# A change to a kernel

A Trainium2 kernel in raw Bass. Each change is traced through the code before it is run; then its result is given, and at the end why.

## The inputs

From the reference program:

~~~python
kernel_name = 'mk_xattn_seq_d4_seqx_r8_592f67'
~~~

The reference program's inputs, by name, type and shape:

~~~text
x: float32 [32, 64, 256]
ctx_2048: float32 [32, 64, 256]
mask_BxS2_ik0: int32 [32, 64]
mask_BxS2_bf1: bool [32, 64]
L0_xattn_ln1_scale: float32 [256]
L0_xattn_ln1_offset: float32 [256]
L0_xattn_wq1: float32 [256, 2048]
L0_xattn_bq1: float32 [2048]
L0_xattn_wk1: float32 [256, 2048]
L0_xattn_bk1: float32 [2048]
L0_xattn_wv1: float32 [256, 2048]
L0_xattn_bv1: float32 [2048]
L0_xattn_wo1: float32 [2048, 256]
L0_xattn_bo1: float32 [256]
L0_xattn_bias_k1: float32 [1, 1, 16, 128]
L0_xattn_bias_v1: float32 [1, 1, 16, 128]
L0_xattn_ln2_scale: float32 [256]
L0_xattn_ln2_offset: float32 [256]
L0_xattn_wq2: float32 [256, 2048]
L0_xattn_bq2: float32 [2048]
L0_xattn_wk2: float32 [256, 2048]
L0_xattn_bk2: float32 [2048]
L0_xattn_wv2: float32 [256, 2048]
L0_xattn_bv2: float32 [2048]
L0_xattn_wo2: float32 [2048, 256]
L0_xattn_bo2: float32 [256]
L0_xattn_bias_k2: float32 [1, 1, 16, 128]
L0_xattn_bias_v2: float32 [1, 1, 16, 128]
L0_xattn_ln_mlp_scale: float32 [256]
L0_xattn_ln_mlp_offset: float32 [256]
L0_xattn_w_fc1: float32 [256, 1024]
L0_xattn_b_fc1: float32 [1024]
L0_xattn_w_fc2: float32 [1024, 256]
L0_xattn_b_fc2: float32 [256]
L1_xattn_q_w: float32 [256, 256]
L1_xattn_q_b: float32 [256]
L1_xattn_kv_w: float32 [256, 512]
L1_xattn_kv_b: float32 [512]
L1_xattn_out_w: float32 [256, 256]
L1_xattn_out_b: float32 [256]
L1_xattn_postnorm_w: float32 [256]
L1_xattn_mlp_w1: float32 [256, 1024]
L1_xattn_mlp_b1: float32 [1024]
L1_xattn_mlp_w2: float32 [1024, 256]
L1_xattn_mlp_b2: float32 [256]
L2_xattn_ln1_w: float32 [256]
L2_xattn_ln1_b: float32 [256]
L2_xattn_q_w: float32 [256, 256]
L2_xattn_q_b: float32 [256]
L2_xattn_k_w: float32 [256, 256]
L2_xattn_k_b: float32 [256]
L2_xattn_v_w: float32 [256, 256]
L2_xattn_v_b: float32 [256]
L2_xattn_cproj_w: float32 [256, 256]
L2_xattn_cproj_b: float32 [256]
L2_xattn_ln2_w: float32 [256]
L2_xattn_ln2_b: float32 [256]
L2_xattn_fc_w: float32 [256, 1024]
L2_xattn_fc_b: float32 [1024]
L2_xattn_proj_w: float32 [1024, 256]
L2_xattn_proj_b: float32 [256]
L3_xattn_Wg: float32 [32, 64]
L3_xattn_bg: float32 [32]
L3_xattn_Wtheta: float32 [32, 64]
L3_xattn_btheta: float32 [32]
L3_xattn_Wphi: float32 [32, 64]
L3_xattn_bphi: float32 [32]
L3_xattn_Wz: float32 [64, 32]
L3_xattn_bz: float32 [64]
L3_xattn_gamma: float32 [64]
L3_xattn_beta: float32 [64]
~~~

## The kernel

This version passes the check below. Parts that the changes do not touch are left out, as marked.

~~~python
import math
from contextlib import ExitStack
import numpy as np
import concourse.bass as bass
from concourse import mybir
from concourse.alu_op_type import AluOpType as ALU
F32 = mybir.dt.float32
F32R = mybir.dt.float32r
I32 = mybir.dt.int32
U8 = mybir.dt.uint8
BF16 = mybir.dt.bfloat16
ACT = mybir.ActivationFunctionType
AX = mybir.AxisListType
P = 128
NB, SEQ, D = 32, 64, 256
TOK = NB * SEQ
TILES = TOK // P
KT = D // P
FF = 4 * D
FT = FF // P
CH = 512
NCH = TOK // CH
TPC = CH // P
# ... lines 24 to 27 left out
NHP = H0 // 2
UPP = 2 * NCH
UNITS = NHP * UPP
# ... lines 31 to 48 left out
ROWS = ("bo1", "bo2", "b_fc2", "out_b", "mlp_b2", "cproj_b", "proj_b", "l1v", "l2v", "bg")
# ... lines 50 to 52 left out
    def done(self, ins):
        ins.then_inc(self.sem, 1)
    def wait(self, eng, n):
        eng.wait_ge(self.sem, n + (self.base + 1))
# ... lines 57 to 63 left out
def build(nc, wpack, ctxT, ctx_tok, x_in, mask1, mask2, cols_in, rows_in, vb_in, out, spill):
    ctx = ExitStack()
    with ctx:
        def sb(name, cols, dt=F32):
            return ctx.enter_context(nc.sbuf_tensor(name, [P, cols], dt))
        def semaphore(name):
# ... lines 70 to 83 left out
        def each(t, k):
            return t.rearrange("p (a n) -> p a n", a=1).to_broadcast([P, k, t.shape[1]])
        x_sb = cut(sb("x_sb", TILES * D)[:, :], TILES)
# ... lines 87 to 92 left out
        rows = cut(sb("rows", len(ROWS) * D)[:, :], len(ROWS))
# ... lines 94 to 98 left out
        def carve(tensor, sizes):
            at, got = 0, []
# ... lines 101 to 108 left out
        def row(name):
            return rows[:, ROWS.index(name), :]
        ident = col("ident", 0, P)
        s_cols, s_rows, s_ctx, s_raw, s_vb, s_mask, s_spill, s_back, s_out = (
            semaphore("s_" + s) for s in "cols rows ctx raw vb mask spill back out".split())
        s_x = [semaphore(f"s_x{c}") for c in range(NCH)]
# ... lines 115 to 153 left out
        def split_act(e, n, b, nth, pair):
            e.wait_ge(s_raw, n * 16 + 16)
            w_used.wait(e, n - 2)
            if pair:
                e.activation(hbias[b], raw[:, PACK:PCOLS], ACT.Copy)
            for k in range(F_PIECES):
                a = slice(k * PACK // F_PIECES, (k + 1) * PACK // F_PIECES)
                f_hi.done(e.activation(W[b][0][:, a], raw[:, a], ACT.Copy))
        def split_dve(e, n, b, nth, pair=False):
            if pair:
                pair_bias(e, n, b)
            w_lo.wait(e, n - 1)
            for k in range(F_PIECES):
                a = slice(k * PACK // F_PIECES, (k + 1) * PACK // F_PIECES)
                f_hi.wait(e, nth * F_PIECES + k)
                ins = e.tensor_tensor(W[b][1][:, a], raw[:, a], W[b][0][:, a].bitcast(F32), ALU.subtract)
            w_lo.done(ins)
        @on("sp")
        def _(e):
            e.dma_start(cols[:, :], cols_in[:, :]).then_inc(s_cols, 16)
            x_tiles = x_in.rearrange("(t p) d -> p t d", p=P)
            for c in range(NCH):
                tiles = slice(c * TPC, (c + 1) * TPC)
                e.dma_start(x_sb[:, tiles, :], x_tiles[:, tiles, :]).then_inc(s_x[c], 16)
# ... lines 178 to 182 left out
            e.dma_start(rows.rearrange("p r d -> p (r d)"), rows_in[:].partition_broadcast(P)).then_inc(s_rows, 16)
            with e.Fori(1, NPAIR) as n:
                w_lo.wait(e, n - 1)
                e.dma_start(raw[:, :], wpack[bass.ds(n, 1), :, :].rearrange("a p n -> (a p) n")).then_inc(s_raw, 16)
                v_diff.wait(e, n - 1)
                e.dma_start(vraw, vb_in[bass.ds(n, 1), :].rearrange("a d -> (a d)").partition_broadcast(P)).then_inc(s_vb, 16)
            with e.Fori(NPAIR, NPACK) as n:
                w_lo.wait(e, n - 1)
                e.dma_start(raw[:, :], wpack[bass.ds(n, 1), :, :].rearrange("a p n -> (a p) n")).then_inc(s_raw, 16)
# ... lines 192 to 197 left out
        def context_dve(e):
            for k in range(KT):
                c_hi.wait(e, k)
                c_lo.done(e.tensor_tensor(cT[1][:, k, :], ctxraw[:, k, :], cT[0][:, k, :].bitcast(F32), ALU.subtract))
        N = dict(zip("st ag var sq r1 r2 r3 r4 x lo".split(),
# ... lines 203 to 205 left out
        N |= zip(["ev", "hi"], stages("act", 2, "n_ev n_hi"))
        tn, xn = carve(norm_arena, [KT * CH, TPC * D])
        tn, xn = cut(tn, KT), cut(xn, TPC)
        st6 = cut(small[:, 0:TPC * 6], TPC)
        mv = cut(small[:, 32:32 + TPC * 2], TPC)
        vare, r0, ra, rb, rc, rstd, minus_half = (small[:, 40 + 4 * i:44 + 4 * i] for i in range(7))
        (s_small,) = (s.phase(1) for s in stages("", 0, "s_small"))
        (x_plus,) = stages("pool", 2, "x_plus")
        class Norm:
            def __init__(self, kind, eps, affine, times=1, row=None):
                self.kind, self.eps, self.affine = kind, float(eps), affine
                names = "x T ev hi lo".split()
                if kind != "none":
                    names += "st ag var pow r1 r2 r3 r4".split()
                if kind == "rms":
                    names.append("sq")
                self.s = {k: N[k].phase(times * NCH * (KT if k in ("ev", "hi", "lo") else 1)) for k in names}
                self.row = row
                self.x_plus = x_plus.phase(times * NCH) if row is not None or times > 1 else None
            def split(self, e, c, l=0):
                self.s["lo"].wait(e, l * (NCH * KT) + c * KT + (KT - 1))
            def dve(self, e, c, l=0):
                self.dve_stats(e, c, l)
                self.dve_x(e, c, l)
            def dve_stats(self, e, c, l=0):
                s, kind, g = self.s, self.kind, l * NCH + c
                if kind != "none":
                    s["x"].wait(e, g - 1)
                    settled(e)
                    for j in range(TPC):
                        ins = e.bn_stats(st6[:, j, :], x_sb[:, bass.ds(c * TPC + j, 1), :].rearrange("p a d -> p (a d)"))
                    s["st"].done(ins)
                    s["st"].wait(e, g)
                    settled(e)
                    for j in range(TPC):
                        ins = e.bn_aggr(mv[:, j, :], st6[:, j, :])
                    s["ag"].done(ins)
                    s["ag"].wait(e, g)
                    if kind == "rms":
                        s["sq"].done(e.tensor_tensor(ra, mv[:, :, 0], mv[:, :, 0], ALU.mult))
                        s["sq"].wait(e, g)
                        s["var"].done(e.scalar_tensor_tensor(vare, ra, self.eps, mv[:, :, 1], ALU.add, ALU.add))
                    else:
                        s["var"].done(e.tensor_scalar(vare, mv[:, :, 1], self.eps, None, ALU.add))
            def dve_x(self, e, c, l=0):
                s, kind, g = self.s, self.kind, l * NCH + c
                if kind != "none":
                    s["var"].wait(e, g)
                    s["pow"].wait(e, g)
                    s["r1"].done(e.tensor_tensor(ra, r0, r0, ALU.mult))
                    s["r1"].wait(e, g)
                    s["r2"].done(e.tensor_tensor(rb, ra, vare, ALU.mult))
                    s["r2"].wait(e, g)
                    s["r3"].done(e.tensor_scalar(rc, rb, -0.5, 1.5, ALU.mult, ALU.add))
                    s["r3"].wait(e, g)
                    s["r4"].done(e.tensor_tensor(rstd, r0, rc, ALU.mult))
                    s["r4"].wait(e, g)
                s["T"].wait(e, g - 1)
                settled(e)
                for j in range(TPC):
                    xt = x_sb[:, bass.ds(c * TPC + j, 1), :].rearrange("p a d -> p (a d)")
                    if kind == "layer":
                        ins = e.tensor_scalar(xn[:, j, :], xt, mv[:, j, 0:1], rstd[:, j:j + 1], ALU.subtract, ALU.mult)
                    elif kind == "rms":
                        ins = e.tensor_scalar(xn[:, j, :], xt, rstd[:, j:j + 1], None, ALU.mult)
                    else:
                        ins = e.tensor_copy(xn[:, j, :], xt)
                s["x"].done(ins)
            def dve_lo(self, e, c, l=0):
                for k in range(KT):
                    self.s["hi"].wait(e, (l * NCH + c) * KT + k)
                    self.s["lo"].done(e.tensor_tensor(hT[1][:, k, bass.ds(c * CH, CH)], tn[:, k, :],
                                                      hT[0][:, k, bass.ds(c * CH, CH)].bitcast(F32), ALU.subtract))
            def pool(self, e, c, row=None, l=0):
                g = l * NCH + c
                if self.kind != "none":
                    self.s["var"].wait(e, g)
                    self.s["pow"].done(e.tensor_tensor(r0, vare, minus_half, ALU.pow))
                if row is not None:
                    self.s["x"].wait(e, g)
                    settled(e)
                    xs = x_sb[:, bass.ds(c * TPC, TPC), :]
                    self.x_plus.done(e.tensor_tensor(xs, xs, each(row, TPC), ALU.add))
            def pe(self, e, c, banks, l=0):
                g = l * NCH + c
                self.s["x"].wait(e, g)
                self.s["ev"].wait(e, g * KT - 1)
                for k in range(KT):
                    for j in range(TPC):
                        ins = e.transpose(ps[:, banks[k], j * P:(j + 1) * P], xn[:, j, k * P:(k + 1) * P], ident)
                self.s["T"].done(ins)
            def act(self, e, c, banks, l=0):
                for part in range(2 * KT):
                    self.act_part(e, c, banks, part, l)
            def act_part(self, e, c, banks, part, l=0):
                s, g, k = self.s, l * NCH + c, part % KT
                if part < KT:
                    s["T"].wait(e, g)
                    s["lo"].wait(e, g * KT - 1)
                    settled(e)
                    s["ev"].done(e.activation(tn[:, k, :], ps[:, banks[k], :], ACT.Identity,
                                              bias=self.affine(l, KT + k), scale=self.affine(l, k)))
                else:
                    s["ev"].wait(e, g * KT + k)
                    s["hi"].done(e.activation(hT[0][:, k, bass.ds(c * CH, CH)], tn[:, k, :], ACT.Copy))
        def static_affine(name):
            return lambda l, j: col(name, j)
        got = carve(arena, [CH] * 2 + [BPC * KEYS0] * 2 + [TPC * D] * 2 + [TPC * KEYS0] * 2 + [TPC * P] * 2)
        qs, ks, vs, sm, pts = got[0:2], *([cut(g, k) for g in got[a:a + 2]] for a, k in ((2, BPC), (4, TPC), (6, TPC), (8, TPC)))
        oT = [[split_arena[:, (2 * b + i) * CH:(2 * b + i + 1) * CH] for i in range(2)] for b in range(4)]
        amax, asum, arec = ([small[:, 80 + 16 * i + 8 * b:84 + 16 * i + 8 * b] for b in range(2)] for i in range(3))
        A = {k: s.phase(2 * UNITS) for k, s in zip(
            "kb q k V qe ke ve S mx sub exp sum rec nrm T pt O oh ol wo acc".split(),
            stages("", 0, "a_kb a_q a_k a_V a_qe a_ke a_ve a_S a_mx a_sub a_exp a_sum a_rec a_nrm a_T a_pt a_O a_oh a_ol a_wo a_acc"))}
# ... lines 320 to 326 stand in the diff
            def __init__(self, t, i, l):
                self.t, self.i, self.l = t, i, l
            def live(self, d):
                return self.i is not None or 0 <= self.t + d < UNITS
            def wait(self, e, name, d=0):
                if self.i is None and self.t + d < 0:
                    return
                n = self.l * UNITS + (self.t + d)
                A[name].wait(e, n if self.i is None else self.i * (2 * UPP) + n)
            def wait_pack(self, e, w):
                n = self.l * NHP + w
                w_lo.wait(e, n if self.i is None else self.i * 2 + n)
        def pe_step(e, z):
            t = z.t
            if z.live(0):
# ... lines 342 to 344 left out
                z.wait(e, "kb")
                z.wait(e, "sub", -2)
                for n in range(BPC):
                    h = n % 2 * SEQ
# ... lines 349 to 364 stand in the diff
                        a = off + k * D + hd * DH0
                        ins = split3(e, ps[:, bank, :], [x[:, a:a + DH0] for x in W[w % 2]],
                                     [x[:, k, c * CH:(c + 1) * CH] for x in src], k == 0, k == KT - 1)
                    A[name].done(ins)
            if z.live(-1):
# ... lines 370 to 375 stand in the diff
                A["T"].done(ins)
            if z.live(1):
                u = t + 1
                w, c, hf = u // UPP, u % UPP // 2, u % 2
                z.wait(e, "ve")
                for j in range(2):
                    a = (c * TPC + hf * 2 + j) * P
# ... lines 383 to 385 left out
                                     j == 0 and k == 0, k == KT - 1)
                A["V"].done(ins)
            if z.live(-1):
                u = t - 1
# ... lines 390 to 397 stand in the diff
                A["O"].done(ins)
            if z.live(-3):
# ... lines 400 to 405 stand in the diff
                        ins = split3(e, ps[:, BW, j * D:(j + 1) * D], [x[:, a:a + P] for x in oT[(v // 2 * 2 + hd) % 4]],
                                     [x[:, (6 + hd) * D:(7 + hd) * D] for x in W[v // UPP % 2]],
                                     j == 0 and hd == 0, hd == 1)
                A["wo"].done(ins)
            if z.live(-4) and (t - 4) % UPP == UPP - 1:
                z.wait(e, "wo", -4)
# ... lines 412 to 417 stand in the diff
            if z.live(1):
                u = t + 1
                b = u % 2
                if u % UPP == 0:
                    z.wait_pack(e, u // UPP)
                z.wait(e, "S", -1)
                z.wait(e, "q", 1)
                A["qe"].done(e.activation(qs[b], ps[:, BQ, :], ACT.Identity, bias=head_col(u, 0)))
                z.wait(e, "k", 1)
                A["ke"].done(e.activation(ks[b][:, :, 0:SEQ], cut(ps[:, BK, :], BPC), ACT.Identity, bias=head_col(u, 1)))
            if z.live(-1):
                u = t - 1
                z.wait(e, "T", -1)
                z.wait(e, "O", -3)
                src = cut(ps[0:SEQ, BT, :], TPC)
                e.activation(pts[u % 2][0:SEQ, :, 0:SEQ], src[:, :, 0:SEQ], ACT.Copy)
                A["pt"].done(e.activation(pts[u % 2][SEQ:P, :, SEQ:P], src[:, :, SEQ:P], ACT.Copy))
# ... lines 435 to 440 stand in the diff
                u = t + 1
                if u % UPP == 0:
                    z.wait_pack(e, u // UPP)
                z.wait(e, "S", -1)
                A["kb"].done(e.tensor_copy(ks[u % 2][:, :, SEQ:KEYS0], each(head_col(u, 2), BPC)))
            if z.live(0):
                b = t % 2
                s3 = cut(ps[:, BS[b], 0:TPC * KEYS0], TPC)
                z.wait(e, "S")
                A["mx"].done(e.tensor_reduce(amax[b], s3, axis=AX.X, op=ALU.max))
                z.wait(e, "mx")
                z.wait(e, "T", -2)
                A["sub"].done(e.tensor_tensor(sm[b], s3, many(amax[b], KEYS0), ALU.subtract))
            if z.live(-4):
                v = t - 4
                z.wait(e, "wo", -4)
                if z.i is None and v == 0:
                    norm0.x_plus.wait(e, z.l * NCH + (NCH - 1))
                xs = x_sb[:, v % UPP * 2:v % UPP * 2 + 2, :]
                z.wait(e, "acc", -5)
                A["acc"].done(e.tensor_tensor(xs, cut(ps[:, BW, :], 2), xs, ALU.add))
            if z.live(0):
                b = t % 2
                z.wait(e, "exp")
                A["sum"].done(e.tensor_reduce(asum[b], sm[b], axis=AX.X, op=ALU.add))
                z.wait(e, "sum")
                A["rec"].done(e.reciprocal(arec[b], asum[b]))
                z.wait(e, "rec")
                A["nrm"].done(e.tensor_tensor(sm[b][:, :, 0:SEQ], sm[b][:, :, 0:SEQ], many(arec[b], SEQ), ALU.mult))
            if z.live(1):
# ... lines 471 to 474 left out
                A["ve"].done(e.tensor_tensor(vs[u // 2 % 2][:, 2 * hf:2 * hf + 2, :], cut(ps[:, BV, :], 2),
                                             each(vdiff[u // UPP % 2], 2), ALU.add))
            if z.live(-1):
                u = t - 1
                z.wait(e, "oh", -1)
                A["ol"].done(e.scalar_tensor_tensor(oT[u % 4][1], ps[:, BO, :], head_col(u, 3),
                                                    oT[u % 4][0].bitcast(F32), ALU.add, ALU.subtract))
        def run_units(e, step, l, head, tail):
            lead, turn, drain = 5, 2 * UPP, 4
            trips = (UNITS - 1 - lead) // turn
            for t in range(-1, lead):
                step(e, Step(t, None, l))
                head(e, t)
            with e.Fori(0, trips) as i:
                for t in range(lead, lead + turn):
                    step(e, Step(t, i, l))
            for t in range(lead + trips * turn, UNITS + drain):
                step(e, Step(t, None, l))
                tail(e, t - (UNITS - UPP))
        @on("dve")
        def _(e):
# ... lines 496 to 583 stand in the diff
            def run(e):
                chunk(e, 0, True, False)
                with e.Fori(1, NCH - 1) as c:
                    chunk(e, c, False, False)
                chunk(e, NCH - 1, False, True)
            return run
        M = dict(zip("W1 W2".split(), stages("pe", 2, "m_W1 m_W2")))
        M |= zip("gel gh".split(), stages("act", 2, "m_gel m_gh"))
        M |= zip("gl res".split(), stages("dve", 2, "m_gl m_res"))
# ... lines 593 to 596 left out
        def mlp(which, func, norm, nxt, out_row, residual, before, seam):
            s = {k: v.phase(NCH * (1 if k == "res" else FT)) for k, v in M.items()}
            xr, x0 = (r_plus.phase(NCH), 0) if residual is not None else (norm.x_plus, 2 * NCH if which == 0 else 0)
            l = 2 if which == 0 else 0
            pack = (2 * NHP, 2 * NHP + 3, 2 * NHP + 6)[which]
            w1, w2 = [cut(w, KT) for w in W[pack % 2]], [cut(w, FT) for w in W[(pack + 1) % 2]]
            base = x_sb if residual is None else residual
            nth = None if seam is None else next(FAST)
            banks = (6, 7)
            def behind(c, first):
                return (norm, NCH - 1) if first else (nxt, c - 1)
# ... lines 608 to 614 stand in the diff
                    s["W2"].wait(e, g - 2)
                    s["gl"].done(e.tensor_tensor(gsp[f % 2][1], gelu[:, f % 2, :], gsp[f % 2][0].bitcast(F32), ALU.subtract))
                    n, m = behind(c, first)
# ... lines 618 to 625 stand in the diff
                xr.wait(e, c + x0)
                rt = base[:, bass.ds(c * TPC, TPC), :]
                s["res"].done(e.tensor_tensor(x_sb[:, bass.ds(c * TPC, TPC), :],
                                              ps[:, 2:4, :].rearrange("p b (t d) -> p (b t) d", d=D), rt, ALU.add))
                if last and seam is not None:
                    split_dve(e, seam, seam % 2, nth)
            @by_chunks
# ... lines 633 to 638 stand in the diff
                    s["gl"].wait(e, g - 2)
                    s["gel"].done(e.activation(gelu[:, f % 2, :], ps[:, f % 2, :], func, bias=col(f"fb{which}", f)))
                    s["gel"].wait(e, g)
                    s["W2"].wait(e, g - 2)
                    s["gh"].done(e.activation(gsp[f % 2][0], gelu[:, f % 2, :], ACT.Copy))
                    n, m = behind(c, first)
                    if n is not None and f >= 4:
                        n.act_part(e, m, banks, f - 4, l if first else 0)
                if last and seam is not None:
# ... lines 648 to 660 stand in the diff
                    ins = split3(e, ps[:, f % 2, :], [w[:, k, f * P:(f + 1) * P] for w in w1],
                                 [x[:, k, bass.ds(c * CH, CH)] for x in hT], k == 0, k == KT - 1)
                s["W1"].done(ins)
            @by_chunks
            def pe(e, c, first, last):
                if first:
                    before["pe"](e)
# ... lines 668 to 673 stand in the diff
                    elif not last:
                        norm.split(e, c + 1, l)
                        up(e, c + 1, 0)
                    if first and f == 0:
                        w_lo.wait(e, pack + 1)
                    s["gl"].wait(e, c * FT + f)
                    if f == 0:
                        s["res"].wait(e, c - 1)
                    for j in range(TPC):
                        ins = split3(e, ps[:, 2 + j // 2, j % 2 * D:(j % 2 + 1) * D],
                                     [g[:, j * P:(j + 1) * P] for g in gsp[f % 2]],
                                     [w[:, f, :] for w in w2], f == 0 and j % 2 == 0, f == FT - 1)
                    s["W2"].done(ins)
                    if f == 3:
                        n, m = behind(c, first)
                        if n is not None:
                            n.pe(e, m, banks, l if first else 0)
                    if last and f == FT - 2:
                        s["W1"].wait(e, NCH * FT - 1)
                        e.sem_inc(w_used.sem, 1)
# ... lines 694 to 702 left out
        H = dict(zip("pj S T PV out".split(), stages("pe", 2, "h_pj h_S h_T h_PV h_out")))
        H |= zip("c ea exp pt ah".split(), stages("act", 2, "h_c h_ea h_exp h_pt h_ah"))
        H |= zip("cl ev m mx neg rec a1 a2 al res".split(),
# ... lines 706 to 708 left out
        G = H1 // 2
        PW = 2 * DH1
        def narrow(layer, nk, norm, nxt, qb, kb, vb, out_row, mask, before):
            own = nk > SEQ
            nsrc = nk // SEQ
            pack = 2 * NHP + 2 + 3 * (layer - 1)
# ... lines 715 to 723 left out
            banks = (4, 5)
            per = {"pj": NPJ, "ea": NQK, "ev": NV, "c": 1, "cl": 1, "ah": 1, "al": 1, "out": 2, "res": 2}
            s = {k: v.phase(NCH * per.get(k, BPC)) for k, v in H.items()}
            xr = r_plus.phase(NCH) if out_row else norm.x_plus
# ... lines 728 to 730 left out
            mraw, qz, v_sb, pt, aT, tmp, maskb, kT = carve(
# ... lines 732 to 736 left out
            v_sb, pt, aT, tmp = cut(v_sb, vt), cut(pt, G), cut(aT, KT), cut(tmp, KT)
# ... lines 738 to 740 left out
            at = 2048 - KT * CH if not own else 0
            asp = [cut(split_arena[:, 2048 * i + at:2048 * i + at + KT * CH], KT) for i in range(2)]
            def kv_parts(i, c):
                for k in range(KT):
                    dst = cut(kv[i][:, k, :], BPC)
                    yield dst[:, :, 0:SEQ], cut(cT[i][:, k, bass.ds(c * CH, CH)], BPC)
                    if own:
                        yield dst[:, :, SEQ:nk], cut(hT[i][:, k, bass.ds(c * CH, CH)], BPC)
            def kv_free(e, c):
# ... lines 750 to 752 left out
                norm.split(e, c)
# ... lines 754 to 765 left out
            def behind(c, first):
                return (norm, NCH - 1) if first else (nxt, c - 1)
            def project(e, c, i):
                bank = ps[:, bank_of[i], :]
                if i < 4:
                    s["m"].wait(e, c * BPC - 1)
                    if i == 0:
                        norm.split(e, c)
                elif i < NQK:
# ... lines 775 to 777 left out
                if i < NQK:
# ... lines 779 to 781 left out
                    for k in range(KT):
                        ins = split3(e, bank, [w[:, w0 + k * D + m * P:w0 + k * D + (m + 1) * P] for w in wb],
                                     [x[:, k, bass.ds(c * CH, CH)] for x in rhs], k == 0, k == KT - 1)
# ... lines 785 to 806 left out
            def pe(e, c, first, last):
                if first:
# ... lines 809 to 812 left out
                    norm.s["ev"].wait(e, (NCH - 1) * KT - 1)
# ... lines 814 to 818 left out
                for u in range(BPC + LAG):
                    g = c * BPC + u
                    h, b = g - LAG, (u - LAG) % 2
                    if u >= LAG:
                        s["nrm"].wait(e, h)
                        s["pt"].wait(e, h - 1)
                        if u == LAG:
                            s["ev"].wait(e, c * NV + (NV - 1))
                        if u == 5:
                            n, m = behind(c, first)
                            n.s["ev"].wait(e, m * KT + (KT - 1))
# ... lines 830 to 847 left out
                    if u >= LAG:
                        s["pt"].wait(e, h)
                        s["a2"].wait(e, h - 2)
                        at = 0 if own else b * SEQ
# ... lines 852 to 859 left out
                    if u == 4:
                        n, m = behind(c, first)
                        s["pt"].wait(e, h)
# ... lines 863 to 882 left out
            def act(e, c, first, last):
# ... lines 884 to 901 left out
                for u in range(BPC + LAG):
                    g = c * BPC + u
                    if u >= LAG:
# ... lines 905 to 907 left out
                        at = 0 if own else b * SEQ
                        src = ps[0:nk, banks[0]:banks[1] + 1, :].rearrange("p b (t n) -> p (b t) n", n=P)
                        s["pt"].done(e.activation(pt[at:at + nk, :, :], src, ACT.Copy))
                    n, m = behind(c, first)
                    if u in (4, 5):
                        for part in range(KT):
                            n.act_part(e, m, banks, (u - 4) * KT + part)
# ... lines 915 to 929 left out
                if last:
# ... lines 931 to 933 left out
                    if pack + 2 < NPACK:
                        split_act(e, pack + 2, pack % 2, nth_pack, False)
# ... lines 936 to 938 left out
            def residual(e, c):
                xr.wait(e, c)
                for i in range(2):
                    s["out"].wait(e, c * 2 + i)
                    xs = x_sb[:, bass.ds(c * TPC + 2 * i, 2), :]
                    s["res"].done(e.tensor_tensor(xs, cut(ps[:, OUT[i], :], 2), xs, ALU.add))
            @by_chunks
            def dve(e, c, first, last):
                if first:
# ... lines 948 to 959 left out
                for u in range(BPC + LAG):
                    g = c * BPC + u
                    if u < BPC:
# ... lines 963 to 966 left out
                        mk = each(maskb[:, bass.ds(g * SEQ, SEQ)], G).rearrange("p (b t) n -> p b t n", t=KT)
                        s["S"].wait(e, g)
                        s["T"].wait(e, g - NT)
                        if first and u == 0:
                            mask_ok.wait(e, 1)
                        ins = e.tensor_tensor(t4[:, :, :, 0:SEQ], sps[:, :, :, 0:SEQ], mk, ALU.add)
# ... lines 973 to 980 left out
                        for i in range(2 * u, min(2 * u + 2, NV)):
# ... lines 982 to 984 left out
                            if own:
                                ins = e.tensor_tensor(v_sb[:, 2 * i:2 * i + 2, :], cut(bank, 2), each(row(vb), 2), ALU.add)
                            else:
                                ins = e.tensor_tensor(v_sb[:, i, :], bank[:, 0:D], row(vb), ALU.add)
                            s["ev"].done(ins)
# ... lines 990 to 993 left out
                    if u >= LAG:
# ... lines 995 to 1002 left out
                        s["a2"].done(e.scalar_tensor_tensor(aT[:, :, (u - LAG) * SEQ:(u - LAG + 1) * SEQ], xv[:, :, 0:SEQ],
                                                            col("even"), tmp, ALU.mult, ALU.add))
                    if u in (2, 3):
                        n, m = behind(c, first)
                        (n.dve_stats, n.dve_x)[u - 2](e, m)
                    if u == 6:
                        n, m = behind(c, first)
                        n.dve_lo(e, m)
                    if u == BPC + 1 and not own and not last:
                        kv_dve(e, c + 1)
                if last:
                    split_output(e, c)
                    residual(e, c)
                    if pack + 2 < NPACK:
                        split_dve(e, pack + 2, pack % 2, nth_pack)
            @by_chunks
            def pool(e, c, first, last):
                if first:
                    split_pool(e, pack + 1, (pack + 1) % 2, nth_pool, False)
                for u in range(1, BPC + 1):
                    h = c * BPC + (u - 1)
                    s["rec"].wait(e, h)
                    t = tt[(u - 1) % NT]
                    s["nrm"].done(e.tensor_tensor(t, t, many(recs[(u - 1) % 2], nk), ALU.mult))
                    if u == 2:
                        n, m = behind(c, first)
                        n.pool(e, m, n.row)
                    if u == 5 and out_row:
                        if first:
                            before["pool"](e)
                        norm.s["x"].wait(e, c)
                        settled(e)
                        xs = x_sb[:, bass.ds(c * TPC, TPC), :]
                        xr.done(e.tensor_tensor(xs, xs, each(row(out_row), TPC), ALU.add))
# ... lines 1037 to 1051 stand in the diff
        rms1 = Norm("rms", 1e-6, static_affine("rms"))
        narrow1 = narrow(1, 2 * SEQ, norm1, rms1, "l1q", "l1k", "l1v", "out_b", mask1,
                         last_of(mlp0["res"]) | {"act": spill_tokens, "pool": lambda e: e.wait_ge(s_spill, 16)})
        def fetch_tokens(e):
            narrow1["res"].wait(e, 2 * NCH - 1)
            e.dma_start(resid, spill.rearrange("(t p) d -> p t d", p=P)).then_inc(s_back, 16)
        norm2 = Norm("layer", 1e-5, static_affine("l2n"), row=row("cproj_b"))
        mlp1 = mlp(1, ACT.Gelu_apprx_tanh, rms1, norm2, "mlp_b2", resid,
                   last_of(narrow1["res"], 2 * NCH - 1) | {"act": fetch_tokens, "pool": lambda e: e.wait_ge(s_back, 16)},
                   2 * NHP + 5)
        norm2m = Norm("layer", 1e-5, static_affine("l2m"), row=row("proj_b"))
        narrow2 = narrow(2, SEQ, norm2, norm2m, "l2q", "l2k", "l2v", None, mask2, last_of(mlp1["res"]))
        mlp2 = mlp(2, ACT.Gelu_apprx_tanh, norm2m, None, None, None, last_of(narrow2["res"], 2 * NCH - 1), None)
        Z = {k: v.phase(TILES) for k, v in zip("F pj T Y wy".split(), stages("pe", 4, "z_F z_pj z_T z_Y z_wy"))}
        Z |= {k: v.phase(TILES) for k, v in zip("exp pe pt ye".split(), stages("act", 4, "z_exp z_pe z_pt z_ye"))}
        Z |= {k: v.phase(TILES) for k, v in zip("mx neg rec ge we st".split(),
                                                 stages("dve", 4, "z_mx z_neg z_rec z_ge z_we z_st"))}
        Z |= {k: v.phase(TILES) for k, v in zip("xc nrm".split(), stages("pool", 4, "z_xc z_nrm"))}
# ... lines 1070 to 1082 left out
        class Tile:
            def __init__(self, t, i):
                self.t, self.i = t, i
            def live(self, d):
                return self.i is not None or 0 <= self.t + d < TILES
            def n(self, d=0):
                return self.t + d if self.i is None else self.i * NZ + (self.t + d)
            def wait(self, e, name, d=0):
                Z[name].wait(e, self.n(d))
        def z_pe(e, z):
            t = z.t
            if z.live(-2):
                b = t % 2
                z.wait(e, "nrm", -2)
                z.wait(e, "pt", -3)
                for a in range(2):
                    for jh in range(2):
                        for ih in range(2):
                            at = (2 * jh + ih) * P
                            ins = e.transpose(ps[:, 4 + a, at:at + P], ff[b][:, 2 * a + ih, jh * P:(jh + 1) * P], ident)
# ... lines 1103 to 1117 left out
            if z.live(1):
# ... lines 1119 to 1121 left out
                e.wait_ge(s_ct[b], turns if z.i is None else z.i * (16 * NZ // 2) + turns)
# ... lines 1123 to 1130 left out
            if z.live(-2):
                z.wait(e, "pt", -2)
# ... lines 1133 to 1139 left out
        def z_act(e, z):
            t = z.t
            if z.live(-2):
                z.wait(e, "T", -2)
                z.wait(e, "Y", -3)
                Z["pt"].done(e.activation(cut(fT, 2), ps[:, 4:6, :], ACT.Copy))
# ... lines 1146 to 1164 left out
        def z_dve(e, z):
# ... lines 1166 to 1174 left out
            if z.live(1):
                z.wait(e, "pj", 1)
                z.wait(e, "Y", -3)
                Z["ge"].done(e.tensor_tensor(gx[(t + 1) % 4], cut(ps[:, 1, 0:4 * CI], 2), each(row("bg")[:, 0:2 * CI], 2), ALU.add))
            if z.live(-3):
                z.wait(e, "wy", -3)
                dst = wy[:, bass.ds(z.n(-3), 1), :].rearrange("p a d -> p (a d)")
# ... lines 1182 to 1211 left out
        def _(e):
            mlp2["res"].wait(e, NCH - 1)
            with e.Fori(0, TILES // 2) as i:
                for b in range(2):
                    Z["pj"].wait(e, i * 2 + (b - 2))
                    e.dma_start(cx[b], ctx_tok[bass.ds(i * 2 + b, 1), :, :].rearrange("a p d -> (a p) d")).then_inc(s_ct[b], 16)
# ... lines 1218 to 1260 left out
        def _(e):
            to = out.rearrange("(t p) d -> p t d", p=P)
            for c in range(NCH):
                z_o.wait(e, c)
                e.dma_start(to[:, c * TPC:(c + 1) * TPC, :], x_sb[:, c * TPC:(c + 1) * TPC, :]).then_inc(s_out, 16)
# ... lines 1266 to 1280 left out
def kernel(**inputs):
# ... lines 1282 to 1343 left out
    rows = np.concatenate([v[f0 + "bo1"], v[f0 + "bo2"], v[f0 + "b_fc2"], v[f1 + "out_b"], v[f1 + "mlp_b2"],
# ... lines 1345 to 1359 left out
~~~

## The check

Each version is built for the chip and then run in the instruction-level simulator with its race detector on. The run must end, and the outputs must be finite and agree with the reference within bounds. A version can fail by a data race, a semaphore race, a deadlock, NaN or inf, wrong values, a read of memory that it has not written, or a refusal by the build. The simulator fills memory that was never written with NaN and refuses most reads of bytes that still belong to an earlier tile. The race detector takes semaphore waits and drains, with what follows from them, as order. Queue order serves between TensorE's matmuls and transposes, except in the row-tile case below; on another engine it does not order a compute instruction's write after an earlier compute instruction's read, whatever the distance. It also counts as data races, when nothing orders them, two engines on one PSUM bank and 32-partition quadrant, reads included; two matmuls from different row tiles of one tiling mode into one bank and quadrant; and two Pool instructions in which different Q7 cores both read or both write the same 16 partitions, the cores being counted from each operand's start partition. A wait on an engine's compute instruction covers its earlier compute instructions. Most reads of SBUF or PSUM bytes last written under another tensor's name are refused, padding included.

## Change 1, to the kernel above

~~~diff
--- before.py
+++ after.py
@@ -320,7 +320,8 @@
         (pt_zero,) = (s.phase(1) for s in stages("", 0, "pt_zero"))
         BQ, BK, BV, BS, BT, BO, BW = 0, 1, 2, (3, 4), 5, 6, 7
         norm0 = Norm("layer", 1e-5, lambda l, j: cols[:, bass.ds(l * 2 * KT + (COLS["ln1"][0] + j), 1)], times=3)
-        NB0, NB0_LAST = (BQ, BK), (BO, BW)
+        NB0, NB0_HEAD = (BQ, BK), (BT, BW)
+        NORM_STEP = {0: 1, 1: 2, 3: 3}
         def head_col(u, what):
             return hbias[u // UPP % 2][:, 2 * what + u % 2:2 * what + u % 2 + 1]
         class Step:
@@ -349,16 +350,19 @@
                     ins = e.matmul(ps[h:h + SEQ, BS[b], n // 2 * KEYS0:(n // 2 + 1) * KEYS0],
                                    qs[b][:, n * SEQ:(n + 1) * SEQ], ks[b][:, n, :], start=True, stop=True)
                 A["S"].done(ins)
+            if z.i is None and t in NORM_STEP:
+                z.wait(e, "pt", -2)
+                norm0.pe(e, NORM_STEP[t], NB0_HEAD, z.l)
             if z.live(1):
                 u = t + 1
                 w, c, hd = u // UPP, u % UPP // 2, u % 2
                 if u % UPP == 0:
                     z.wait_pack(e, w)
-                if z.i is None and u in (0, 2, 4):
-                    norm0.split(e, NCH - 1 if u == 4 else u // 2, z.l)
+                if z.i is None and u in (0, 2, 4, 5):
+                    norm0.split(e, (u + 1) // 2, z.l)
                 if z.i is None and u == 0:
                     c_lo.wait(e, KT - 1)
-                    norm0.s["ev"].wait(e, (z.l * NCH + (NCH - 1)) * KT - 1)
+                    norm0.s["ev"].wait(e, (z.l * NCH + 1) * KT - 1)
                 for off, src, bank, name, read in ((0, hT, BQ, "q", "qe"), (2 * D, cT, BK, "k", "ke")):
                     z.wait(e, read)
                     for k in range(KT):
@@ -370,6 +374,8 @@
                 b = (t - 1) % 2
                 z.wait(e, "nrm", -1)
                 z.wait(e, "pt", -2)
+                if z.i is None and t in NORM_STEP:
+                    norm0.s["ev"].wait(e, (z.l * NCH + NORM_STEP[t] + 1) * KT - 1)
                 settled(e)
                 for n in range(TPC):
                     ins = e.transpose(ps[0:SEQ, BT, n * P:(n + 1) * P], sm[b][:, n, 0:SEQ], ident)
@@ -390,8 +396,6 @@
                 z.wait(e, "pt", -1)
                 z.wait(e, "ve", -1 if u % 2 else 0)
                 z.wait(e, "ol", -2)
-                if z.i is None and t == 1:
-                    norm0.s["ev"].wait(e, (z.l * NCH + NCH) * KT - 1)
                 for n in range(TPC):
                     ins = e.matmul(ps[:, BO, n * P:(n + 1) * P], vs[u // 2 % 2][:, n, u % 2 * DH0:(u % 2 + 1) * DH0],
                                    pts[u % 2][:, n, :], start=True, stop=True)
@@ -400,6 +404,8 @@
                 v = t - 3
                 z.wait(e, "ol", -3 if v % 2 else -2)
                 z.wait(e, "acc", -4)
+                if z.i is None and t in NORM_STEP:
+                    norm0.s["ev"].wait(e, (z.l * NCH + NORM_STEP[t] + 1) * KT - 1)
                 for j in range(2):
                     a = (v % 2 * 2 + j) * P
                     for hd in range(2):
@@ -412,6 +418,10 @@
                 e.sem_inc(w_used.sem, 1)
         def act_step(e, z):
             t = z.t
+            head = z.i is None and t in NORM_STEP
+            if head:
+                for k in range(KT):
+                    norm0.act_part(e, NORM_STEP[t], NB0_HEAD, k, z.l)
             if z.live(0):
                 z.wait(e, "sub")
                 A["exp"].done(e.activation(sm[t % 2], sm[t % 2], ACT.Exp, scale=1.0 / math.sqrt(DH0)))
@@ -435,6 +445,9 @@
                 z.wait(e, "O", -1)
                 z.wait(e, "wo", -5 if u % 2 else -4)
                 A["oh"].done(e.activation(oT[u % 4][0], ps[:, BO, :], ACT.Identity, bias=head_col(u, 3)))
+            if head:
+                for k in range(KT):
+                    norm0.act_part(e, NORM_STEP[t], NB0_HEAD, KT + k, z.l)
         def dve_step(e, z):
             t = z.t
             if z.live(1):
@@ -496,88 +509,78 @@
             s_small.done(e.memset(minus_half, -0.5))
             s_small.wait(e, 0)
             e.wait_ge(s_cols, 16)
-            for c in range(NCH):
-                e.wait_ge(s_x[c], 16)
-                norm0.dve_stats(e, c)
-                if c > 0:
-                    norm0.dve_lo(e, c - 1)
-                if c == NCH - 1:
-                    context_dve(e)
-                norm0.dve_x(e, c)
-                if c == 0:
-                    split_dve(e, 0, 0, 0, True)
+            e.wait_ge(s_x[0], 16)
+            norm0.dve(e, 0)
+            split_dve(e, 0, 0, 0, True)
+            norm0.dve_lo(e, 0)
+            context_dve(e)
             c_lo.wait(e, KT - 1)
             e.memset(pts[0], 0.0)
             pt_zero.done(e.memset(pts[1], 0.0))
+            for c in range(1, NCH):
+                e.wait_ge(s_x[c], 16)
             with e.Fori(0, 2) as l:
                 def head(e, t):
-                    if t == 1:
-                        norm0.dve_lo(e, NCH - 1, l)
-                    if t == 2:
+                    for c, at in ((1, -2), (2, -1), (3, 1)):
+                        if t == at:
+                            norm0.dve_stats(e, c, l)
+                        if t == (-2, 0, 2)[c - 1]:
+                            norm0.dve_x(e, c, l)
+                        if NORM_STEP.get(t) == c:
+                            norm0.dve_lo(e, c, l)
+                    if t == 4:
                         split_dve(e, l * NHP + 1, 1, l + 1, True)
                 def tail(e, k):
-                    c = (k - 5) // 2
-                    if k >= 5 and k % 2:
-                        A["acc"].wait(e, l * UNITS + (UNITS - UPP + 2 * c + 1))
-                        norm0.dve_stats(e, c, l + 1)
-                    elif k >= 6:
-                        norm0.dve_x(e, c, l + 1)
-                        if c > 0:
-                            norm0.dve_lo(e, c - 1, l + 1)
+                    if k == 5:
+                        A["acc"].wait(e, l * UNITS + (UNITS - UPP + 1))
+                        norm0.dve_stats(e, 0, l + 1)
+                    if k == 6:
+                        norm0.dve_x(e, 0, l + 1)
+                    if k == 8:
+                        norm0.dve_lo(e, 0, l + 1)
+                head(e, -2)
                 run_units(e, dve_step, l, head, tail)
-                norm0.dve_x(e, NCH - 1, l + 1)
-                norm0.dve_lo(e, NCH - 2, l + 1)
+        def nothing(e, t=None):
+            return None
         @on("act")
         def _(e):
             e.wait_ge(s_cols, 16)
-            for c in range(NCH - 1):
-                norm0.act(e, c, NB0)
-                if c == 0:
-                    split_act(e, 0, 0, 0, True)
+            norm0.act(e, 0, NB0)
+            split_act(e, 0, 0, 0, True)
             context_act(e)
             pt_zero.wait(e, 0)
             with e.Fori(0, 2) as l:
                 def head(e, t):
-                    if t == 0:
-                        norm0.act(e, NCH - 1, NB0_LAST, l)
-                    if t == 2:
+                    if t == 4:
                         split_act(e, l * NHP + 1, 1, l + 1, True)
                 def tail(e, k):
-                    if k >= 7 and k % 2:
-                        norm0.act(e, (k - 7) // 2, NB0, l + 1)
+                    if k == 7:
+                        norm0.act(e, 0, NB0, l + 1)
                 run_units(e, act_step, l, head, tail)
         @on("pe")
         def _(e):
             e.wait_ge(s_cols, 16)
-            for c in range(NCH - 1):
-                norm0.pe(e, c, NB0)
+            norm0.pe(e, 0, NB0)
             with e.Fori(0, 2) as l:
-                def head(e, t):
-                    if t == 0:
-                        norm0.pe(e, NCH - 1, NB0_LAST, l)
                 def tail(e, k):
-                    if k >= 7 and k % 2:
-                        norm0.pe(e, (k - 7) // 2, NB0, l + 1)
-                run_units(e, pe_step, l, head, tail)
+                    if k == 7:
+                        norm0.pe(e, 0, NB0, l + 1)
+                run_units(e, pe_step, l, nothing, tail)
+        def out_row(l):
+            return rows[:, bass.ds(l, 1), :].rearrange("p a d -> p (a d)")
         @on("pool")
         def _(e):
-            def out_row(l):
-                return rows[:, bass.ds(l, 1), :].rearrange("p a d -> p (a d)")
             s_small.wait(e, 0)
-            for c in range(NCH):
-                norm0.pool(e, c)
             e.wait_ge(s_rows, 16)
-            for c in range(NCH):
-                norm0.s["x"].wait(e, c)
-                xs = x_sb[:, c * TPC:(c + 1) * TPC, :]
-                norm0.x_plus.done(e.tensor_tensor(xs, xs, each(row("bo1"), TPC), ALU.add))
+            norm0.pool(e, 0, row("bo1"))
             with e.Fori(0, 2) as l:
+                for c in range(1, NCH):
+                    norm0.pool(e, c, out_row(l), l)
                 with e.Fori(0, NHP // 2 - 1) as i:
                     for b in range(2):
                         split_pool(e, l * NHP + i * 2 + (2 + b), b, l * (NHP - 1) + i * 2 + b, True)
                 split_pool(e, l * NHP + NHP, 0, l * (NHP - 1) + (NHP - 2), True)
-                for c in range(NCH):
-                    norm0.pool(e, c, out_row(l + 1), l + 1)
+                norm0.pool(e, 0, out_row(l + 1), l + 1)
         FAST = iter(range(4, NPACK))
         POOLED = iter(range(2 * (NHP - 1), NPACK))
         def by_chunks(chunk):
@@ -608,7 +611,11 @@
             @by_chunks
             def dve(e, c, first, last):
                 if first and which == 0:
+                    norm.dve(e, 1, l)
                     split_dve(e, pack + 1, (pack + 1) % 2, 3)
+                    norm.dve_lo(e, 1, l)
+                    norm.dve(e, 2, l)
+                    norm.dve_lo(e, 2, l)
                 for f in range(FT):
                     g = c * FT + f
                     s["gh"].wait(e, g)
@@ -618,8 +625,8 @@
                     if n is not None:
                         if f == 1 and not first:
                             s["res"].wait(e, m)
-                        if f in (1, 2) and not (first and which == 0):
-                            (n.dve_stats, n.dve_x)[f - 1](e, m)
+                        if f in (1, 2):
+                            (n.dve_stats, n.dve_x)[f - 1](e, m, l if first else 0)
                         if f == FT - 1:
                             n.dve_lo(e, m, l if first else 0)
                 s["W2"].wait(e, c * FT + (FT - 1))
@@ -633,6 +640,8 @@
             def act(e, c, first, last):
                 if first and which == 0:
                     split_act(e, pack + 1, (pack + 1) % 2, 3, False)
+                    for j in (1, 2):
+                        norm.act(e, j, (2, 3) if j == 1 else banks, l)
                 for f in range(FT):
                     g = c * FT + f
                     s["W1"].wait(e, g)
@@ -648,13 +657,16 @@
                     split_act(e, seam, seam % 2, nth, False)
             @by_chunks
             def pool(e, c, first, last):
+                if first and which == 0:
+                    for j in (1, 2):
+                        norm.pool(e, j, row(out_row), l)
                 if residual is not None:
                     rt = base[:, bass.ds(c * TPC, TPC), :]
                     settled(e)
                     xr.done(e.tensor_tensor(rt, rt, each(row(out_row), TPC), ALU.add))
                 n, m = behind(c, first)
-                if n is not None and not (first and which == 0):
-                    n.pool(e, m, n.row)
+                if n is not None:
+                    n.pool(e, m, row(out_row) if first and which == 0 else n.row, l if first else 0)
             def up(e, c, f):
                 s["gel"].wait(e, c * FT + (f - 2))
                 for k in range(KT):
@@ -668,6 +680,9 @@
                     norm.split(e, 0, l)
                     w_lo.wait(e, pack)
                     up(e, 0, 0)
+                    if which == 0:
+                        for j in (1, 2):
+                            norm.pe(e, j, (2, 3) if j == 1 else banks, l)
                 for f in range(FT):
                     if f + 1 < FT:
                         up(e, c, f + 1)
@@ -1037,15 +1052,13 @@
             for name, part in (("pe", pe), ("act", act), ("dve", dve), ("pool", pool)):
                 todo[name].append(part)
             return s
-        def nothing(e):
-            return None
         def after(steps, n):
             return lambda e: steps.wait(e, n)
         def last_of(steps, n=NCH - 1):
             return {e: after(steps, n) for e in ("pe", "act")} | {"pool": nothing}
         norm1 = Norm("none", 0.0, static_affine("one"))
         mlp0 = mlp(0, ACT.Gelu, norm0, norm1, "b_fc2", None,
-                   {"pe": after(norm0.s["ev"], (3 * NCH - 1) * KT - 1), "act": nothing, "pool": nothing}, 2 * NHP + 2)
+                   {"pe": after(norm0.s["ev"], (2 * NCH + 1) * KT - 1), "act": nothing, "pool": nothing}, 2 * NHP + 2)
         def spill_tokens(e):
             mlp0["res"].wait(e, NCH - 1)
             e.dma_start(spill.rearrange("(t p) d -> p t d", p=P), x_sb).then_inc(s_spill, 16)
~~~

### Trace

1. Hunks in order.
 - NB0_HEAD=(BT,BW)=(5,7) replaces (6,7); NORM_STEP={0:1,1:2,3:3}.
 - pe_step: `norm0.pe` after S at t=0,1,3; split waits at u=0,2,4,5; ev wait at u=0 is now chunk 0's; ev waits added before T and wo; O's ev wait removed.
 - act_step: ev parts first and hi parts last at t=0,1,3.
 - DVE: chunk 0 only before the loop, chunks 1..3 in `head`, chunk 0 of l+1 in `tail`; split of pack 1 moves from t=2 to t=4.
 - ACT, PE and Pool loops follow; `nothing` moves earlier and `out_row` moves outward.
 - mlp0: chunks 1 and 2 of l=2 at its start, banks (2,3) and (6,7); chunk 3 behind f=1,2,3,4..7.

2. Counting. g=l*NCH+c must rise by one on every Norm semaphore. DVE: g=0; then 1,2,3 in heads and 4 in the tail of l=0; 5,6,7 and 8 in l=1; mlp0 gives 9, 10 and, by `behind`, 11. PE, ACT and Pool give the same series. That is 12=3*NCH. x_plus also reaches 11, and mlp0 waits at c+8.

3. First head, l=0. `head(e,-2)`: stats(1), x(1), the latter after T(0) from PE and pow(1) from Pool. Pool reaches pool(1) after pool(0), which needs x(0). head(-1): stats(2). PE at t=0 issues S(0), then `norm0.pe` of chunk 1, which needs x(1) and ev of chunk 0. ACT step 0 writes tn after T(1) and lo(0), then exp(0), qe(1), ke(1), hi(1). DVE step 0 waits exp(0); head(0) then does lo(1) after hi(1), and x(2) after T(1). No later PE step feeds any of these, so t=0 closes.

4. Does t=1 form a cycle? PE: S(1), then T of chunk 2, needing x(2) from head(0). ACT begins with ev(2), needing T(2) and lo(1), both available. PE projects u=2 after `norm0.split(e, (u+1)//2)` = chunk 1, ready at head(0). PE T(0) waits nrm(0) and ev(2). ACT pt(0), then oh(0) after O(0), then hi(2). DVE ol(0) waits oh(0), which precedes hi(2); head(1) does lo(2), stats(3). head(2) does x(3) after T(2). No cycle.

5. t=3: PE S(3), then `z.wait(e, "pt", -2)` = pt(1), the last reader of bank 5, since T(2) is issued later in this step. Bank 7 has no wo yet in this layer. T(2) and wo(0) both wait ev((l*4+4)*2-1), covering chunk 3. ACT's ev(3) needs lo(2) from head(1); hi(3) comes after oh(2), and head(3) takes it for lo(3). Projection u=4 at t=3 needs chunk 2 (lo at head(1)). Chunk 3 is first used at u=6, t=5, inside Fori where no split wait stands; the u=5 wait at t=4 asks for (5+1)//2=3, and PE passes it before the Fori.

6. Could banks 5 and 7 still be read by layer 0 when l=1 starts? Negative waits return at once, so `pt,-2` and `acc,-4` give nothing at t=0,1. Bank 7's last reader is acc(UNITS-1) on DVE. PE waits x(5), issued on DVE after it, and a wait covers that engine's earlier instructions. Bank 5's last reader was awaited by O(UNITS-1) through `pt,-1`. Chunk 1's ev read is awaited by chunk 2's `ev` wait at g*KT-1.

7. The removed O wait guarded bank 6 against NB0_LAST, which used (BO,BW). Norm no longer uses bank 6 in the heads. O(0) of l=1 against ol(UNITS-1): kb(0) is a later DVE instruction that PE has awaited. ol had itself waited oh. Closed.

8. Removed waits on `A["acc"]` for chunks 1..3: does bn_stats read x_sb before the accumulate has landed? acc(n) waits acc(n-1), so after acc(UNITS-1) is issued, all through UNITS-2 are known complete; chunks 1 and 2 end at UNITS-3. Chunk 3 needs UNITS-1; stats(3) comes after waits on st(1) and x(2), both later DVE instructions. Chunk 0 at k=5: step UNITS-3 issued acc(UNITS-7), and the wait names UNITS-UPP+1, the same unit.

9. Tail. k=6 x(0) needs T of chunk 3 of this layer. PE at k=7 writes banks 0,1, in a step without a projection; the last q,k were read for S(UNITS-1). The exact operand waits on lines 342-344 are left out, but that placement of chunk 0 is not altered. ACT at k=7 does ev and hi; DVE k=8 does lo. PE at u=0 of l=1 waits lo of chunk 0 and ev(4). hT chunks 1..3 are rewritten only in the next head, after q(0) of that layer, hence after all older projections.

10. x_sb between Pool and DVE. Pool adds the row after x(c). acc(0) at t=4 waits x_plus(l*4+3), and x(3) was issued at head(2). Pool's in-order chunks make that wait cover 0..2. Rows: chunk 0 of l+1 gets out_row(l+1), chunks 1..3 get out_row(l), and mlp0 gets b_fc2=rows[2] on all four. xn is rewritten only after T(g-1); r0 and vare are handed over by var/pow/x as before.

11. Pack 1 split at t=4: both ACT and DVE do it after their step 4. First use is u=8, t=7, with wait_pack. In l=1 its w_used wait is for pack NHP-1, incremented at t=UNITS+3 of l=0. Pool's pack 2 comes after x(3) and needs w_lo of pack 1; PE's steps 5 and 6 have no direct wait on either.

12. mlp0 start. DVE: x(9), split pack+1, lo(9), x(10), lo(10). ACT: split_act, ev/hi(9), ev/hi(10). PE: ev(8), up(0,0) into bank 0, T(9) into banks 2,3, T(10) into 6,7. T(9) waits x(9), so DVE's readers of BV and BS[0] are past. T(10) waits x(10) and ev(9): ol, acc and oh are past. W2 at f=0 overwrites banks 2,3 after ev(9), awaited by pe(10). DVE's split needs ACT f_hi, and ACT's split has no wait on DVE, raw being freed by the earlier pack. Chunk 11: x at f=2, T after W2(3), ACT parts at f=4..7 with lo(10) done, lo at f=7 after hi. PE asks chunk 1's split at the chunk seam. No cycle.

13. Names. `nothing(e, t=None)` serves both call forms; `out_row` inside mlp and narrow is the parameter. Contents of `settled` and the arenas are unseen; norm_arena was already live in heads and mlp0.

14. Weighing: every bank handover, count and cross-engine chain checked closes. The riskiest access is chunk 1's transpose into bank 7 at l=1, t=0, closed by `self.s["x"].wait(e, g)` in `Norm.pe`. The forecast is that the version passes.

Verdict before the run: it passes the check (chance of passing: 86 in 100).

### Result

The version passed the check.

## Why change 1 passed

A near version deadlocked:

~~~text
DeadlockException: Deadlock detected!
simulate(): machine quiescent with 7 timeline(s) still parked — deadlock:
  Core 0: PE waits for DVE, DVE waits for PE.
  The program has branches, so an instruction said to be still to come may never run.
  Core 0: PE is stuck at I-7598 (EventSemaphore, just before kernel.py:126): n_lo (Sem130) is 8 and must be >= 10. DVE I-3111 (TensorTensor, kernel.py:277) adds 1 on each pass of its loop, and DVE is stuck in that loop at I-3229; 37 more instructions would add to it.
[cut]
~~~

From that version to this one:

~~~diff
--- before.py
+++ after.py
@@ -359,6 +359,6 @@
                 if u % UPP == 0:
                     z.wait_pack(e, w)
-                if z.i is None and u in (0, 2, 4):
-                    norm0.split(e, NCH - 1 if u == 4 else u // 2, z.l)
+                if z.i is None and u in (0, 2, 4, 5):
+                    norm0.split(e, (u + 1) // 2, z.l)
                 if z.i is None and u == 0:
                     c_lo.wait(e, KT - 1)
~~~

The tightest place is the projection in `pe_step`. With NCH = 4 and UPP = 8, chunk 3 is now normalised inside step t=3: PE transposes it there, ACT ends that step with its `hi` parts, and DVE produces `lo` only in `head(e, 3)`, after its own step 3. The printed line `norm0.split(e, (u + 1) // 2, z.l)` asks for chunks 0, 1 and 2 at u = 0, 2, 4, and for chunk 3 at u = 5, that is t=4, one step after `head(3)`. Units 6 and 7, the first to read chunk 3, follow on PE.

The near version asked for `NCH - 1` at u = 4, in PE step 3. PE then stops before it projects unit 4 and issues O(2). ACT's oh(2) needs O(2), and DVE's ol(2) in step 3 needs oh(2), so `head(3)` is never reached. That chain runs through ACT. The message's direct "DVE waits for PE" is likely the wait for V(4) ahead of `ve` in the same DVE step, since PE issues V(4) only after the blocked projection. The lines with that wait (471 to 474) are left out. `n_lo` is short by 10 - 8 = 2 = KT increments, one chunk's worth. The phase base is not printed, so the message alone does not name the chunk. The split waits are all that differs between the two versions, and the one at u = 4 asks for chunk 3. The old kernel could ask at u = 4, because `norm0.dve_lo(e, NCH - 1, l)` ran at t=1. The deciding rule comes from the code: a wait inside a step must not need work the other engine does after that step, when something that engine must finish first sits behind the wait.

On a chip. No chip run of this version is shown, and a pass in the simulator leaves that open.

The trace in hindsight. Steps 4 and 5 decided it: chunk 1 is asked for at u = 2, chunk 2 at u = 4, and chunk 3 at u = 5 in t=4, after `head(3)`. Recounted, (5+1)//2 = 3, and u = 6 falls at t=5, the first `Fori` step. Step 14 ranks bank 7 as riskiest, though the near version's run broke on the split wait that step 5 had already closed. Step 9 rested partly on the left-out lines 342-344, and step 13 left `settled` and the arenas unseen; the pass settles these for the simulator only.

To carry over. When a software pipeline moves a chunk's production into later steps, place each consumer wait against the step in which the other engine issues the producer, and check that nothing that engine must finish first sits behind the wait.
